# A change to a kernel

A Trainium2 kernel in raw Bass. Each change is traced through the code before it is run; then its result is given, and at the end why.

## The inputs

From the reference program:

~~~python
kernel_name = 'mk_decoder_preln_d1_seqx_r8_9d40ed'
~~~

The reference program's inputs, by name, type and shape:

~~~text
x: float32 [4, 512, 128]
ctx_1024: float32 [4, 77, 128]
L0_attn_w_norm_in: float32 [128]
L0_attn_conv_w: float32 [128, 4]
L0_attn_conv_b: float32 [128]
L0_attn_wq: float32 [128, 512]
L0_attn_wk: float32 [128, 512]
L0_attn_wv: float32 [128, 1024]
L0_attn_w_out: float32 [1024, 128]
L0_attn_w_spike: float32 [128, 512]
L0_attn_w_au: float32 [128, 64]
L0_attn_b_au: float32 [64]
L0_attn_w_ad: float32 [64, 512]
L0_attn_b_ad: float32 [512]
L0_attn_alpha_spike: float32 [1, 8, 64]
L0_attn_w_beta: float32 [128, 8]
L0_attn_b_beta: float32 [8]
L0_attn_beta_spike: float32 [1, 8, 64]
L0_attn_w_hn: float32 [8, 128]
L0_attn_w_u1: float32 [128, 64]
L0_attn_b_u1: float32 [64]
L0_attn_w_u2: float32 [64, 128]
L0_attn_b_u2: float32 [128]
L0_attn_w_ffn: float32 [128]
L0_attn_w_ff1: float32 [128, 512]
L0_attn_w_ff3: float32 [128, 512]
L0_attn_w_ff2: float32 [512, 128]
L0_xattn_Wq: float32 [128, 1024]
L0_xattn_bq: float32 [1024]
L0_xattn_Wk: float32 [128, 1024]
L0_xattn_bk: float32 [1024]
L0_xattn_Wv: float32 [128, 1024]
L0_xattn_bv: float32 [1024]
L0_xattn_Wo: float32 [1024, 128]
L0_xattn_bo: float32 [128]
L0_xattn_ln_gamma: float32 [128]
L0_xattn_ln_beta: float32 [128]
L0_ffn_k0: bool [256, 512]
L0_ffn_k1: bool [512, 512]
L0_ffn_k2: bool [512, 128]
L0_ffn_s0: float32 []
L0_ffn_s1: float32 []
L0_ffn_s2: float32 []
~~~

## The kernel

This version passes the check below. Parts that the changes do not touch are left out, as marked.

~~~python
from contextlib import ExitStack
import concourse.bass as bass
from concourse import mybir
P = 128
F32 = mybir.dt.float32
U32 = mybir.dt.uint32
U8 = mybir.dt.uint8
ACT = mybir.ActivationFunctionType
ALU = mybir.AluOpType
AX = mybir.AxisListType
VEC = {}
_at = 0
# ... lines 13 to 18 left out
NVEC = _at
def decoder_kernel(nc, x, ctx_in, vec_in, wq, wk, w_spike, wv, w_out, w_au, w_ad, w_beta, w_u1, w_u2,
                   w_ff1, w_ff3, w_ff2, Wq, Wk, Wv, Wo, k0, k1, k2, out):
    B, T, D = x.shape
    TOK = B * T
    NT = TOK // P
    DK, DV = 64, 128
    HP = wq.shape[1] // P
    C = 64
    NC = T // C
    LEVELS = 6
# ... lines 30 to 37 left out
    with ctx:
        def sb(name, shape, dt=F32):
            return ctx.enter_context(nc.sbuf_tensor(name, shape, dt))
        def sem(name):
            return ctx.enter_context(nc.semaphore(name))
        banks = ctx.enter_context(nc.psum_tensor("banks", [P, 8 * 512], F32))
        bank = [banks[:, 512 * i:512 * i + 512] for i in range(8)]
        qT = sb("qT", [P, HP, TOK])
        kT = sb("kT", [P, HP, TOK])
        gates = sb("gates", [P, 2, HP, TOK])
        aT, bT = gates[:, 0], gates[:, 1]
        zT = sb("zT", [P, TOK])
        hT = sb("hT", [P, TOK])
# ... lines 51 to 56 left out
        mask = sb("mask", [P, LEVELS, P])
        vec = sb("vec", [P, NVEC])
# ... lines 59 to 73 left out
        def v(name, i=0, rows=P):
            return vec[0:rows, VEC[name][0] + i:VEC[name][0] + i + 1]
# ... lines 76 to 79 left out
        auT_all = region([TOK])
# ... lines 81 to 83 left out
        NQK = 2 * HP
        GROUPS = 4
        ROWS = P // GROUPS
        NPAIR = T // P
        PAIR = T // NPAIR
# ... lines 89 to 100 left out
        sq_buf = region([NQK, T])
        nrm_at = used[0]
        nrm = region([T])
        nrm_e = region([T])
        pick = region([2 * ROWS + 2])
        rr, bh, bz, r2 = [region([NT]) for _ in range(4)]
        prologue_end = used[0]
        mom = sb("mom", [P, 6, NT])
        half = sb("half", [P, NT])
# ... lines 110 to 116 stand in the diff
        def in_pair(t, k):
# ... lines 118 to 123 stand in the diff
            return in_pair(kT[:, k], NPAIR - 2)
        def sig(k):
            return in_pair(qT[:, k % 2], NPAIR - 1)
        conv_diag = in_pair(qT[:, 2], NPAIR - 1)
        def by_batch(ps):
            return ps.rearrange("p (b t) -> p b t", b=B)
        def qk_dst(j, k):
# ... lines 131 to 137 stand in the diff
        sum_done, mean_ok, ss_ok = sem("sum_done"), sem("mean_ok"), sem("ss_ok")
        st, std_ok = sem("st"), sem("std_ok")
        cw_ok, hn_ok, zn_ok = sem("cw_ok"), sem("hn_ok"), sem("zn_ok")
        hn_mm, h0_ok, zn_mm, zT_ok = sem("hn_mm"), sem("h0_ok"), sem("zn_mm"), sem("zT_ok")
        conv_mm, sig_ok, h_ok = sem("conv_mm"), sem("sig_ok"), sem("h_ok")
        sd_mm, sd_ok = sem("sd_mm"), sem("sd_ok")
# ... lines 144 to 146 left out
        bc_mm, qk_ok = sem("bc_mm"), sem("qk_ok")
        charged, fired = sem("charged"), sem("fired")
        NQ_ALL = NQK * NPAIR
        NSD = HP * NPAIR
# ... lines 151 to 157 left out
        def charge(ve, t):
# ... lines 159 to 161 left out
            ve.scalar_tensor_tensor(mem[:, :, t], neg_mem, -0.9, mem[:, :, t], ALU.mult, ALU.add).then_inc(charged, 1)
# ... lines 163 to 174 left out
        spare_at = [HP * TOK]
# ... lines 176 to 178 left out
        beta_ring = spare_region([2, HP, TOK // NC])
        EA = spare_region([3, LEVELS + 1, HP, C])
# ... lines 181 to 185 left out
        Z = region([LEVELS - 1, HP, C])
        X = region([HP, C])
        assert used[0] <= au_at
        used[0] = au_at
        KS = region([2, HP, C])
        tot_two = [[None] + [region([HP, C >> l]) for l in range(1, LEVELS)] for _ in range(2)]
# ... lines 192 to 208 left out
        late_mask = region([LEVELS, W])
# ... lines 210 to 246 left out
        NKQ = LEVELS + 1
        NKS = LEVELS
        NTOT = LEVELS - 1
        NINV = LEVELS - 1
        NX = NINV - 1
        NZERO = 6
        NFOLD = LEVELS + 1
# ... lines 254 to 290 left out
            def at_scan(i):
                return i * QUARTER if HP <= i < GATES else None
            for i in range(-3, ROUNDS + 1):
                body(*[at_round(i + k) for k in (-1, 0, 1, 2, 3)], at_gate(i + 7), at_gate(i + 6),
                     at_scan(i + 11), i + 3 if i < -1 else None)
        with nc.Block() as block:
# ... lines 297 to 305 stand in the diff
                                 (wau_sb, w_au), (wad_sb[0:R], w_ad.rearrange("d (a n) -> d a n", a=HP)),
                                 (wbeta_sb, w_beta),
                                 (wv_sb[:, :, :, :], wv.rearrange("d (a b n) -> d a b n", a=HP, b=2)),
                                 (wu1_sb[:, :], w_u1), (wu2_sb[:, :], w_u2)):
                    sp.dma_start(dst, src).then_inc(w_loaded, 16)
                sp.wait_ge(beta_mm, GATES)
                sp.dma_start(ctx_sb, ctx_in.rearrange("b s d -> s b d")).then_inc(ctx_ld, 16)
                sp.dma_start(wout_sb, w_out.rearrange("(h v) d -> v h d", v=DV)).then_inc(wout_ld, 16)
            @block.gpsimd
            def _(gp):
# ... lines 316 to 331 left out
                def keep_late(l):
                    L = 1 << l
                    late = mask[:, l, :].rearrange("p (j s t) -> p j s t", s=2, t=L)[:, :, 1, :]
                    gp.memset(late, 1.0).then_inc(masks, 1)
                    gp.wait_ge(masks, 2 + 3 * l + 1)
                    keep_block(late, 2 * L, P // (2 * L), L, L, 2 + 3 * l + 1)
                def scales(first, n, done):
                    cols = slice(first * B, (first + n) * B)
                    gp.wait_ge(mean_ok, first + n)
                    gp.wait_ge(ss_ok, first + n)
                    gp.tensor_scalar(spread_eps[:, cols], square_sum[:, cols], 1.0 / D, 1e-5, ALU.mult, ALU.add)\
                        .then_inc(st, 1)
                    gp.wait_ge(st, done + 1)
                    gp.tensor_tensor(inv_std[:, cols], spread_eps[:, cols], half[:, cols], ALU.pow).then_inc(st, 1)
                    gp.wait_ge(st, done + 2)
                    gp.tensor_tensor(total[:, cols], square_sum[:, cols], inv_std[:, cols], ALU.mult).then_inc(st, 1)
                    gp.wait_ge(st, done + 3)
                    gp.tensor_tensor(total[:, cols], total[:, cols], inv_std[:, cols], ALU.mult).then_inc(st, 1)
                    gp.wait_ge(st, done + 4)
                    gp.tensor_scalar(spread_eps[:, cols], total[:, cols], 1.0 / D, 1e-6, ALU.mult, ALU.add)\
                        .then_inc(st, 1)
                    gp.wait_ge(st, done + 5)
                    gp.tensor_tensor(r2[:, cols], spread_eps[:, cols], half[:, cols], ALU.pow).then_inc(st, 1)
                    gp.wait_ge(st, done + 6)
                    gp.tensor_tensor(rr[:, cols], inv_std[:, cols], r2[:, cols], ALU.mult).then_inc(st, 1)
                    gp.wait_ge(st, done + 7)
# ... lines 358 to 367 stand in the diff
                gp.memset(auT_all[R:P], 0.0).then_inc(padded, 1)
                gp.wait_ge(padded, 2)
                scales(1, NPAIR - 1, 7)
                gp.memset(pick, 0.0).then_inc(pick_ok, 1)
                gp.wait_ge(pick_ok, 1)
                for par in range(2):
# ... lines 374 to 382 left out
                gp.wait_ge(h_ok, NPAIR)
                gp.memset(Z, 0.0).then_inc(zeroed, 1)
                gp.wait_ge(ss_mm, 2 * NPAIR)
# ... lines 386 to 388 left out
                def keys(n):
# ... lines 390 to 392 left out
                    gp.wait_ge(qk_ok, NQK * (n.c // 2 + 1))
# ... lines 394 to 413 left out
                def root(n):
                    gp.wait_ge(o_sq, n.it + 1)
                    gp.tensor_tensor(ms[:, 0, :], ms[:, 0, :], ms[:, 3, :], ALU.add).then_inc(ms_ok, 1)
                    gp.wait_ge(ms_ok, n.it + 1)
                    gp.tensor_tensor(ms[:, 1, :], ms[:, 0, :], ms[:, 2, :], ALU.pow).then_inc(rr_ok, 1)
                def body(prev, cur, nxt, aft, aft2, gate, gate_old, scan, ramp):
                    if prev:
                        root(prev)
                    if aft2:
                        keys(aft2)
                        products(aft2)
                rounds(body)
            @block.vector
# ... lines 427 to 433 stand in the diff
                    ve.wait_ge(sig_ok, k + 1)
                    ve.scalar_tensor_tensor(in_pair(hT[:, :], k), by_batch(bank[k % 2]), v("conv_b"), sig(k), ALU.add, ALU.mult)\
                        .then_inc(h_ok, 1)
                def keep_au(k):
                    ve.wait_ge(au_sg, k + 1)
                    ve.scalar_tensor_tensor(in_pair(auT, k), by_batch(bank[AU_BANK][0:R, :]), v("b_au", 0, R),
                                            by_batch(au_sig[:, k % 2]), ALU.add, ALU.mult).then_inc(au_ok, 1)
# ... lines 441 to 445 left out
                def invert(n):
# ... lines 447 to 449 left out
                    ve.tensor_scalar(nrm_e, nrm, 1e-6, None, ALU.add).then_inc(nrm_add, 1)
                    ve.wait_ge(nrm_add, n + 1)
                    ve.reciprocal(nrm_e, nrm_e).then_inc(nrm_inv, 1)
                def scale(k, j):
                    ve.wait_ge(bc_mm, 2 * k + j // GROUPS + 1)
                    ve.wait_ge(raw_ok, k * NQK + j + 1)
                    ve.tensor_tensor(qk_dst(j, k), qk_dst(j, k), by_batch(bank[spread_bank(k, j % GROUPS)]), ALU.mult)\
                        .then_inc(qk_ok, 1)
                def four_scales(k, h):
                    for g in range(GROUPS):
                        scale(k, GROUPS * h + g)
# ... lines 461 to 466 left out
                def scale_query(n):
                    ve.tensor_tensor(KQ[:, n.four, 1], qT[:, :, n.tok], aT[:, :, n.tok], ALU.mult).then_inc(kq_ok, 1)
                def prefix(n, l):
                    ve.wait_ge(lvl_mm, n.it * LEVELS + l + 1)
# ... lines 471 to 481 left out
                def suffix(n, l):
                    first = first_half(KS[:, n.two], l)
                    ve.wait_ge(lvl_mm, n.it * LEVELS + l + 1)
# ... lines 485 to 491 left out
                    ve.tensor_tensor(first, first, by, ALU.mult).then_inc(ks_ok, 1)
                def diagonal(n):
# ... lines 494 to 496 left out
                    ve.tensor_tensor(EA[:, n.three, LEVELS], diag_out, eye.unsqueeze(1).broadcast_to([P, HP, C]), ALU.mult)\
                        .then_inc(aq_ok, 1)
                    ve.wait_ge(aq_ok, n.it + 1)
                def keep(n, l):
                    late = late_mask[:, l].rearrange("p (j t) -> p j t", t=1 << l).bitcast(U32).unsqueeze(1).unsqueeze(1)\
                        .broadcast_to([P, 2, HP, W >> l, 1 << l])
                    pair = EA[:, n.three].rearrange("p e a t -> p e (a t)")[:, l:LEVELS + 1:LEVELS - l]
                    kept = pair.rearrange("p x (a j s t) -> p x a j s t", a=HP, s=2, t=1 << l)[:, :, :, :, 1]
                    if l:
                        ve.wait_ge(e_ok, n.it * LEVELS + l)
                    ve.copy_predicated(kept, late, level_out(l).rearrange("p a x j t -> p x a j t")).then_inc(e_ok, 1)
                def add_x(n, l):
                    ve.wait_ge(x_mm, n.it * NX + l)
                    at_ = first_half(X, l)
                    ve.tensor_tensor(at_, at_, packed(psZX, l), ALU.add).then_inc(x_ok, 1)
                def add_xt(n, l):
                    ve.wait_ge(xt_mm, n.it * NINV + l)
                    at_ = second_half(XT[:, n.two], l)
                    ve.tensor_tensor(at_, at_, packed(psXT, l), ALU.add).then_inc(xt_ok, 1)
                def update(n, half):
# ... lines 517 to 519 left out
                    ve.tensor_tensor(state[:, n.b, heads, :], state[:, n.b, heads, :], value_out[:, heads], ALU.add)\
# ... lines 521 to 527 left out
                def drive(g):
# ... lines 529 to 532 left out
                    ve.scalar_tensor_tensor(zal, spk[:, g.two], v("alpha_spike", g.hp), psG[:, 0:B * C],
                                            ALU.mult, ALU.add).then_inc(zal_ok, 1)
# ... lines 535 to 554 left out
                def body(prev, cur, nxt, aft, aft2, gate, gate_old, scan, ramp):
                    for l in range(1, NINV + 1):
                        h = 6 * (l - 1)
                        if ramp == 0 and l != 3:
                            four_scales(1 + l // 4, (l % 4) // 2 if l < 4 else l - 4)
                        if ramp == 1 and l < 3:
# ... lines 561 to 595 left out
                        suffix(aft2, 0)
                    spike(scan, 6 * NINV + 1)
                    if aft2:
                        diagonal(aft2)
                        keep(aft2, 0)
                    if cur and cur.it == ROUNDS - 2:
                        scale_out()
# ... lines 603 to 609 stand in the diff
                for hp in range(HP):
                    ve.tensor_scalar(bspike_bd[:, hp, :], bdones[:, :], v("beta_spike", hp), None, ALU.mult)\
                        .then_inc(gate_w, 1)
                ve.wait_ge(masks, 2 + 3 * LEVELS)
                for l in range(LEVELS):
                    halves = mask[:, l, :].rearrange("p (x j s t) -> p x j s t", x=2, s=2, t=1 << l)[:, :, :, 1, :]
                    ve.tensor_tensor(late_mask[:, l].rearrange("p (j t) -> p j t", t=1 << l), halves[:, 0], halves[:, 1],
                                     ALU.add).then_inc(folded, 1)
                ve.wait_ge(eye_ok, 1)
                ve.tensor_tensor(eye, ident[:, 0:C], ident[:, C:2 * C], ALU.add).then_inc(folded, 1)
                ve.wait_ge(folded, NFOLD)
                first = [Gate(g) for g in range(HP)]
# ... lines 622 to 637 left out
                spikes(first[0])
                invert(0)
                drive(first[0])
                spikes(first[1])
                done = scan_to(2, done)
                alpha(first[0])
                for j in range(3):
                    scale(0, j)
                done = scan_to(1, done)
                beta(first[0])
                scale(0, 3)
                done = scan_to(2, done)
                drive(first[1])
                spikes(first[2])
                done = scan_to(2, done)
                alpha(first[1])
                for j in range(4, 7):
                    scale(0, j)
                done = scan_to(1, done)
                beta(first[1])
                scale(0, 7)
                done = scan_to(2, done)
                drive(first[2])
                spikes(first[3])
                done = scan_to(2, done)
                alpha(first[2])
                done = scan_to(5, done)
                beta(first[2])
                done = scan_to(4, done)
                drive(first[3])
                done = scan_to(2, done)
                alpha(first[3])
# ... lines 670 to 673 left out
            def _(pe):
                def turn_in(k):
                    pe.wait_ge(hn_ok, k + 1)
                    if k >= 2:
                        pe.wait_ge(h0_ok, k - 1)
                    for b in range(B):
                        last = pe.transpose(bank[6 + k % 2][:, b * PAIR:(b + 1) * PAIR], hn(k)[:, b], ident[:, :])
# ... lines 681 to 687 stand in the diff
                        last = pe.transpose(bank[6 + k % 2][:, b * PAIR:(b + 1) * PAIR], zn(k)[:, b], ident[:, :])
                    last.then_inc(zn_mm, 1)
                def convolve(k):
                    pe.wait_ge(h0_ok, k + 1)
                    if k == 0:
                        pe.wait_ge(consts, 6)
                        pe.wait_ge(cw_ok, PAD + 1)
                    if k >= 2:
                        pe.wait_ge(h_ok, k - 1)
                    for j in range(PAD + 1):
                        last = pe.matmul(bank[k % 2][:, :], conv_diag[:, j, :], h0T[:, :, k * PAIR + j:k * PAIR + j + PAIR],
                                         start=j == 0, stop=j == PAD)
                    last.then_inc(conv_mm, 1)
                def drive_in(n):
# ... lines 702 to 707 stand in the diff
                        .then_inc(sd_mm, 1)
                def gate_in(k):
                    pe.wait_ge(h_ok, k + 1)
                    pe.wait_ge(sd_ok, HP)
                    if k:
                        pe.wait_ge(au_ok, k)
                    pe.matmul(bank[AU_BANK][0:R, :], wau_sb[:, :], in_pair(hT[:, :], k), start=True, stop=True).then_inc(au_mm, 1)
                def project(n, count=1):
                    for m in range(n, n + count):
                        k, j = m // NQK, m % NQK
                        if m < 2:
                            pe.wait_ge(sd_ok, m + 1)
                        else:
                            pe.wait_ge(sq_ok, m - 1)
                        pe.wait_ge(h_ok, k + 1)
                        pe.matmul(bank[project_bank(m)][:, :], (wq_sb if j < HP else wk_sb)[:, j % HP, :], in_pair(hT[:, :], k),
                                  start=True, stop=True).then_inc(qk_mm, 1)
                def sum_squares(k, h):
                    pe.wait_ge(sq_ok, k * NQK + GROUPS * h + GROUPS)
# ... lines 727 to 731 left out
                    at = ROWS - norm_row(k, h)
                    for g, rows in enumerate(group_rows):
                        last = pe.matmul(bank[SS_BANK][rows, :], pick[:, at:at + ROWS], sq_buf[:, GROUPS * h + g, :],
                                         start=k <= 1 and h == 0, stop=k in (0, NPAIR - 1) and h == 1, skip_group_check=True)
                    last.then_inc(ss_mm, 1)
                def spread_norm(k, h):
# ... lines 738 to 745 stand in the diff
                        pe.wait_ge(qk_ok, k * NQK + GROUPS * h)
                    at = DK * norm_row(k, h)
                    for g, rows in enumerate(group_rows):
                        last = pe.matmul(bank[spread_bank(k, g)][:, :], spread[rows, at:at + 2 * DK],
                                         nrm_e[rows, :], start=True, stop=True)
                    last.then_inc(bc_mm, 1)
                def level(n, l):
                    if n.it == 0 and l == 0:
# ... lines 754 to 756 left out
                        pe.wait_ge(sd_ok, NSD)
                        pe.wait_ge(qk_ok, NQK)
# ... lines 759 to 763 left out
                    if n.it or l:
                        pe.wait_ge(e_ok, n.it * LEVELS + l)
                    if l == 0:
                        for head in crossed:
                            (rows, hp), (to, a) = from_head(*head), to_time(*head)
                            pe.matmul(diag_out[to, a], KS[rows, n.two, hp], qT[rows, hp, n.tok],
# ... lines 770 to 776 left out
                def turn_start(n):
                    if n.it == 0:
                        pe.wait_ge(sd_ok, NSD)
# ... lines 780 to 794 left out
                def make_z(n, l):
                    pe.wait_ge(e_ok, n.it * LEVELS + l + 1)
                    if n.it == 0 and l == 1:
                        pe.wait_ge(qk_ok, NQ_ALL)
# ... lines 799 to 802 left out
                    for hp in range(HP):
                        for rows in head_rows:
                            last = pe.matmul(packed(psZX, l)[rows, hp], EA[rows, n.three, l, hp], first_half(X, l)[rows, hp],
# ... lines 806 to 861 left out
                def spike_sums(g):
                    pe.wait_ge(spk_ok, g.n + 1)
                    if g.n == 0:
                        pe.wait_ge(au_ok, NPAIR)
                        pe.wait_ge(padded, 2)
                    if g.n:
                        pe.wait_ge(beta_ok, g.n)
                    pe.matmul(psG[:, 0:B * C], wad_sb[:, g.hp, :], g.tokens(auT_all), start=True, stop=True)
                    pe.matmul(psG[:, B * C:2 * B * C], bdones[:, :], spk[:, g.two], start=True, stop=True)\
                        .then_inc(ab_mm, 1)
                def beta_sums(g):
                    pe.wait_ge(alpha_ok, g.n + 1)
                    if g.n == 0:
                        pe.wait_ge(gate_w, 1 + HP)
                    pe.matmul(psG[:, 0:B * C], wbeta_rep[:, g.hp].rearrange("p a b -> p (a b)"), g.tokens(hT[:, :]),
                              start=True, stop=False, skip_group_check=True)
                    pe.matmul(psG[:, 0:B * C], bspike_bd[:, g.hp, :], spk[:, g.two],
                              start=False, stop=True, skip_group_check=True).then_inc(beta_mm, 1)
                def read_chunk(n):
                    pe.wait_ge(e_ok, (n.it + 1) * LEVELS)
                    pe.wait_ge(o_old, n.it + 1)
                    pe.wait_ge(u_ok, n.it + 1)
                    for hp in range(HP):
                        for rows in head_rows:
                            last = pe.matmul(o_out[rows, hp], EA[rows, n.three, LEVELS, hp], U[rows, hp, :],
# ... lines 887 to 896 left out
                def turn_out(n):
                    pe.wait_ge(on_ok, n.it + 1)
                    for a in range(HP):
                        last = pe.transpose(turned[:, a, :], On[:, a, :], ident[:, :])
                    last.then_inc(yout_mm, 1)
                def body(prev, cur, nxt, aft, aft2, gate, gate_old, scan, ramp):
# ... lines 903 to 908 stand in the diff
                            make_z(nxt, l)
                        if l == 1 and gate_old:
                            beta_sums(gate_old)
                        if l == 2 and nxt:
                            turn_ks(nxt)
                        if cur:
# ... lines 915 to 932 left out
                        if l == 3 and gate:
                            spike_sums(gate)
                    if aft:
                        turn_start(aft)
                    if cur:
                        read_chunk(cur)
                    if aft2:
# ... lines 940 to 949 stand in the diff
                gate_in(0)
                project(0, 2)
                turn_in(1)
                convolve(1)
                project(2, 2)
                turn_in(2)
                gate_in(1)
                convolve(2)
                project(4, 2)
                turn_in(3)
                convolve(3)
                gate_in(2)
                project(6, 2)
# ... lines 963 to 999 stand in the diff
                def square_rows(k):
# ... lines 1001 to 1012 stand in the diff
                    ac.wait_ge(folded, NFOLD)
                    for g, rows in enumerate(group_rows):
                        last = ac.copy(spread[rows].rearrange("p (r d) -> p r d", d=DK),
                                       ident[rows, ROWS * g:ROWS * g + NROW].unsqueeze(2).broadcast_to([ROWS, NROW, DK]))
                    last.then_inc(spread_ok, 1)
                def normal(k):
# ... lines 1019 to 1031 stand in the diff
                    ac.wait_ge(hn_mm, k + 1)
                    ac.activation(in_pair_padded(k), by_batch(bank[6 + k % 2]), ACT.Copy, scale=v("w_norm")).then_inc(h0_ok, 1)
                def in_pair_padded(k):
                    return h0T[:, :, PAD + k * PAIR:PAD + (k + 1) * PAIR]
                def keep_z(k):
                    ac.wait_ge(zn_mm, k + 1)
                    ac.copy(in_pair(zT[:, :], k), by_batch(bank[6 + k % 2])).then_inc(zT_ok, 1)
                def soft_conv(k):
                    ac.wait_ge(conv_mm, k + 1)
                    if k >= 2:
                        ac.wait_ge(h_ok, k - 1)
                    ac.activation(sig(k), by_batch(bank[k % 2]), ACT.Sigmoid, bias=v("conv_b")).then_inc(sig_ok, 1)
                def keep_drive(n):
                    ac.wait_ge(sd_mm, n + 1)
                    ac.mul(in_pair(aT[:, n % HP], n // HP), by_batch(bank[drive_bank(n)]), 2.0).then_inc(sd_ok, 1)
                def soft_au(k):
                    ac.wait_ge(au_mm, k + 1)
                    if k >= 2:
                        ac.wait_ge(au_ok, k - 1)
                    ac.activation(au_sig[:, k % 2], bank[AU_BANK][0:R, :], ACT.Sigmoid, bias=v("b_au", 0, R)).then_inc(au_sg, 1)
                def keep_qk(n, count=1):
# ... lines 1053 to 1059 stand in the diff
                            ac.wait_ge(ss_mm, 2 * (k - 1) + j // GROUPS + 1)
                        ac.activation(sq_buf[:, j, :], bank[project_bank(m)][:, :], ACT.Square).then_inc(sq_ok, 1)
                def norm_root(n):
                    ac.wait_ge(ss_mm, (2, 2 * NPAIR)[n])
                    if n:
                        ac.wait_ge(nrm_add, n)
                    ac.activation(nrm, bank[SS_BANK][:, :], ACT.Sqrt).then_inc(nrm_ok, 1)
# ... lines 1067 to 1069 left out
                def start_xt(n):
# ... lines 1071 to 1073 left out
                    ac.wait_ge(e_ok, n.it * LEVELS + 1)
# ... lines 1075 to 1077 left out
                def copy_start(n):
                    ac.wait_ge(x0_mm, n.it + 1)
                    ac.copy(X, x0_out).then_inc(x0_ok, 1)
# ... lines 1081 to 1083 left out
                def fade(n):
                    ac.wait_ge(dec_ok, n.it + 1)
                    ac.wait_ge(o_old, n.it + 1)
                    for hp in range(HP):
                        last = ac.activation(state[:, n.b, hp, :], state[:, n.b, hp, :], ACT.Copy,
                                             scale=decay[:, n.b, hp:hp + 1])
# ... lines 1090 to 1096 left out
                def square(n, a):
# ... lines 1098 to 1102 left out
                    done = ac.activation(On[:, a, :], o_out[:, a], ACT.Square, scale=DV ** -0.5,
# ... lines 1104 to 1106 left out
                def normalise(n):
                    ac.wait_ge(rr_ok, n.it + 1)
                    for a in range(HP):
                        last = ac.activation(On[:, a, :], o_out[:, a], ACT.Copy, scale=ms[:, 1, a:a + 1])
                    last.then_inc(on_ok, 1)
                def soft_alpha(g):
                    ac.wait_ge(zal_ok, g.n + 1)
                    if g.n:
                        ac.wait_ge(alpha_ok, g.n)
                    ac.activation(al0, zal, ACT.Sigmoid, bias=v("b_ad", g.hp)).then_inc(al0_ok, 1)
                def soft_beta(g):
                    ac.wait_ge(beta_mm, g.n + 1)
                    if g.n:
                        ac.wait_ge(beta_ok, g.n)
                    ac.activation(be0, psG[:, 0:B * C], ACT.Sigmoid, bias=v("b_beta", g.hp)).then_inc(be0_ok, 1)
                def keep_out(n):
                    ac.wait_ge(yout_mm, n.it + 1)
                    for par, dst in enumerate((qT, kT)):
                        ac.copy(dst[:, :, n.tok].rearrange("p (x s) t -> p s x t", s=2),
                                turned[:, 2 * par:2 * par + 2].rearrange("p s (x t) -> p s x t", x=2))\
# ... lines 1127 to 1132 stand in the diff
                            soft_beta(gate_old)
                        if l == 1 and prev:
                            square(prev, 0)
                            square(prev, 1)
                        if l == 2 and nxt:
                            keep_ks(nxt)
# ... lines 1139 to 1153 left out
                        if l == 5 and gate:
                            soft_alpha(gate)
                    if aft:
                        copy_start(aft)
                first = [Gate(g) for g in range(HP)]
                ac.wait_ge(consts, 2)
                ac.activation(nrm[:, 0:1], half[:, 0:1], ACT.Sigmoid)
                square_rows(0)
                square_rows(1)
                square_rows(2)
                taps()
# ... lines 1165 to 1170 stand in the diff
                    keep_drive(n)
                normal(1)
                soft_au(0)
                keep_qk(0, 2)
                keep_h0(1)
                normal(2)
                soft_conv(1)
                keep_qk(2, 2)
                keep_h0(2)
                normal(3)
                soft_au(1)
                soft_conv(2)
                keep_qk(4, 2)
                keep_h0(3)
                soft_conv(3)
# ... lines 1186 to 1217 stand in the diff
        late_at, used[0] = [0], rows_start
        def late_region(shape):
            return region(shape, late, late_at)
        wff1_sb = late_region([FT * P])
        wff3_sb = late_region([FT * P])
        wff2_sb = late_region([FT, D])
# ... lines 1224 to 1235 left out
        NTB = T // P
# ... lines 1237 to 1246 left out
        sq, cen, gate, y1, n0, x1, n1 = [region([T]) for _ in range(7)]
        y_t = region([T])
        sga, sgb, x2, n3 = [late_region([T]) for _ in range(4)]
# ... lines 1250 to 1260 left out
        def H1(b):
            return qT[:, :, row(b)]
# ... lines 1263 to 1273 left out
        ff2_mm, x1_ok, x_in = sem("ff2_mm"), sem("x1_ok"), sem("x_in")
# ... lines 1275 to 1287 left out
        with nc.Block() as block:
            @block.sync
            def _(sp):
                for dst, src in ((wff1_sb, w_ff1), (wff3_sb, w_ff3),
# ... lines 1292 to 1298 left out
                    sp.dma_start(dst, src).then_inc(tw, 16)
                out_v = out.rearrange("b t d -> (b t) d").rearrange("(b n p) d -> b p n d", p=P, n=NTB)
                x_v = x.rearrange("b t d -> (b t) d").rearrange("(b n p) d -> b p n d", p=P, n=NTB)
                sp.dma_start(x_nat, x_v[0]).then_inc(x_in, 16)
                def store(b):
                    sp.wait_ge(row_out, b + 1)
                    sp.dma_start(out_v[b], y_t.rearrange("p (n d) -> p n d", n=NTB)).then_inc(kept, 16)
                for b in range(B):
                    if b + 1 < B:
                        sp.wait_ge(x1_ok, b + 1)
                        sp.dma_start(x_nat, x_v[b + 1]).then_inc(x_in, 16)
# ... lines 1310 to 1312 left out
                sp.wait_ge(kept, 16 * B)
            @block.gpsimd
            def _(gp):
                gp.memset(KB, 0.0).then_inc(kb_zero, 1)
                gp.wait_ge(tw, TW_SIGN)
                gp.tensor_scalar(w0_sb, k0_sb, 2.0, -1.0, ALU.mult, ALU.add).then_inc(signs, 1)
                gp.tensor_scalar(w1_sb, k1_sb, 2.0, -1.0, ALU.mult, ALU.add).then_inc(signs, 1)
                gp.tensor_scalar(w2_sb, k2_sb, 2.0, -1.0, ALU.mult, ALU.add).then_inc(signs, 1)
# ... lines 1321 to 1341 left out
            def _(pe):
# ... lines 1343 to 1365 left out
                def front_out(b, heads):
                    for h in heads:
                        last = pe.matmul(bank[4][:, :], wout_sb[:, h, :], (qT, kT)[h % 2][:, h // 2, row(b)],
# ... lines 1369 to 1399 left out
                def feed_forward(b):
# ... lines 1401 to 1415 left out
                    pe.wait_ge(x_in, b * 16 + 16)
# ... lines 1417 to 1482 left out
                def turn_over(n, ps):
                    for _ in range(n):
# ... lines 1485 to 1598 left out
            def _(ac):
                def square(src, b, k):
                    if b or k:
                        ac.wait_ge(n_mm, b * NORMS + k)
                    ac.activation(sq, src, ACT.Square).then_inc(n_sq, 1)
# ... lines 1604 to 1612 left out
                def front_sig(b):
                    ac.wait_ge(u1_mm, b + 1)
                    ac.activation(u1_gate, bank[5][0:R, :], ACT.Sigmoid, bias=v("b_u1", 0, R)).then_inc(u1_sig, 1)
                def front_gate(b):
# ... lines 1617 to 1619 left out
                    ac.activation(gate, bank[5][:, :], ACT.Sigmoid, bias=v("b_u2")).then_inc(gate_ok, 1)
                def keep_first(b, f):
                    ac.wait_ge(h1_mm, b * F2 + f + 1)
                    ac.activation(H1(b)[:, f, :], bank[(6, 7, 0, 1)[f]][:, :], ACT.Relu, scale=s0x2).then_inc(h1_ok, 1)
                def keep_second(b, f):
                    ac.wait_ge(h2_mm, b * F2 + f + 1)
                    ac.activation(H2(b)[:, f, :], bank[3 if f else 1][:, :], ACT.Relu, scale=s1x2).then_inc(h2_ok, 1)
# ... lines 1627 to 1634 left out
                def keep_keys(b):
                    ac.wait_ge(kb_mm, b + 1)
                    for j in range(2):
                        for par in range(2):
                            rows = slice(DK * par, DK * par + DK)
                            for a in range(4):
                                last = ac.activation(KB[rows, 4 * j + a, par, :],
                                                     bank[j][rows, a * S:(a + 1) * S], ACT.Identity,
                                                     bias=vec[rows, VEC["bk"][0] + 4 * j + a:VEC["bk"][0] + 4 * j + a + 1])
# ... lines 1644 to 1648 left out
                def exponent(b, n):
                    ac.wait_ge(sub_done, (b * NTB + n) * 3 + 3)
                    ac.activation(PR[:, n % 2], PR[:, n % 2], ACT.Exp, scale=DK ** -0.5).then_inc(exp_ok, 1)
# ... lines 1652 to 1658 left out
                def keep_weighed(b, n):
                    ac.wait_ge(weigh_mm, b * NTB + n + 1)
                    for j in range(2 if n + 1 < NTB else 1):
                        for a in range(4):
                            last = ac.activation(XO[:, 4 * j + a, n * P:(n + 1) * P],
                                                 (bank[2], bank[7])[j][:, a * P:(a + 1) * P], ACT.Identity,
                                                 bias=v("bv", 4 * j + a))
# ... lines 1666 to 1672 left out
                for b in range(B + 1):
# ... lines 1674 to 1700 left out
                    if now:
# ... lines 1702 to 1704 left out
                        for a in range(XP):
                            ac.wait_ge(q2_mm, b * XP + a + 1)
                            ac.activation(Q2[:, a, :], bank[4 + a % 3][:, :], ACT.Identity, bias=v("bq", a)).then_inc(q2_ok, 1)
# ... lines 1708 to 1728 left out
            def _(ve):
                def factors(b, k):
                    ve.wait_ge(n_mm, b * NORMS + k + 1)
                    ve.tensor_scalar(stat[:, 0], bank[3][:, 0:NTB], EPS[k], None, ALU.add).then_inc(n_eps, 1)
# ... lines 1733 to 1735 left out
                def front_act(b):
                    ve.wait_ge(u1_sig, b + 1)
                    ve.scalar_tensor_tensor(u1_act, bank[5][0:R, :], v("b_u1", 0, R), u1_gate,
                                            ALU.add, ALU.mult).then_inc(u1_ok, 1)
                def front_y1(b):
# ... lines 1741 to 1744 left out
                    ve.tensor_tensor(y1, gate, zT[:, row(b)], ALU.add).then_inc(y1_ok, 1)
                def add_attention(b):
                    ve.wait_ge(wo_mm, b + 1)
                    ve.scalar_tensor_tensor(ao, bank[0][:, :], v("bo"), n1, ALU.add, ALU.add).then_inc(wo_ok, 1)
                def after_attention(b):
# ... lines 1750 to 1755 left out
                    ve.scalar_tensor_tensor(x2, n2, v("ln_beta"), x1, ALU.add, ALU.add).then_inc(x2_ok, 1)
                    factors(b, 3)
                    ve.tensor_tensor(n3, cen, bank[3][:, :], ALU.mult).then_inc(n_out, 1)
                def feed_forward(b):
# ... lines 1760 to 1768 left out
                    ve.tensor_tensor(x1, y1, bank[0][:, :], ALU.add).then_inc(x1_ok, 1)
                    factors(b, 1)
                    ve.tensor_tensor(n1, cen, bank[3][:, :], ALU.mult).then_inc(n_out, 1)
                def less_max(b, n):
# ... lines 1773 to 1775 left out
                    for j, (a0, na) in enumerate(NP3):
# ... lines 1777 to 1779 left out
                        ve.tensor_reduce(smx[:, n % 2, 0, heads], ps, AX.X, ALU.max).then_inc(mx_ok, 1)
# ... lines 1781 to 1784 left out
                def inverse_sum(b, n):
                    i = b * NTB + n
                    ve.wait_ge(exp_ok, i + 1)
                    ve.tensor_reduce(smx[:, n % 2, 1, :], PR[:, n % 2], AX.X, ALU.add).then_inc(sum_ok, 1)
# ... lines 1789 to 1797 left out
                def keep_weighed_late(b):
                    ve.wait_ge(weigh_mm, (b + 1) * NTB)
                    for a in range(4):
                        last = ve.tensor_scalar(XO[:, 4 + a, (NTB - 1) * P:], bank[7][:, a * P:(a + 1) * P],
                                                v("bv", 4 + a), None, ALU.add)
                    last.then_inc(xo_late, 1)
                def keep_y(b):
                    ve.wait_ge(h3_mm, b + 1)
                    ve.scalar_tensor_tensor(sga, bank[3][:, :], v("s2"), x2, ALU.mult, ALU.add).then_inc(y_ok, 1)
# ... lines 1807 to 1854 left out
def kernel(**inputs):
# ... lines 1856 to 1859 left out
    arrays = {"x": a["x"], "ctx": a["ctx_1024"], "vec": pack_vectors(a, np)}
# ... lines 1861 to 1874 left out
~~~

## The check

Each version is built for the chip and then run in the instruction-level simulator with its race detector on. The run must end, and the outputs must be finite and agree with the reference within bounds. A version can fail by a data race, a semaphore race, a deadlock, NaN or inf, wrong values, a read of memory that it has not written, or a refusal by the build. The simulator fills memory that was never written with NaN and refuses most reads of bytes that still belong to an earlier tile.

## Change 1, to the kernel above

~~~diff
--- before.py
+++ after.py
@@ -110,7 +110,6 @@
         total, neg_mean, square_sum, spread_eps, inv_std = [mom[:, i, :] for i in (0, 1, 2, 3, 5)]
         neg_mem = mom[:, 4, 0:HP * B]
         mem = aT.rearrange("p a (b t) -> p (a b) t", b=B)
-        xn = bT.rearrange("p a t -> p (a t)")[:, 0:TOK].rearrange("p (n d) -> p n d", n=NT)
         NROW = 4 * (NPAIR - 1)
         spread = mask[:, :, :].rearrange("p l t -> p (l t)")
         assert NROW * DK == LEVELS * P
@@ -118,6 +117,8 @@
             return t.rearrange("p (b t) -> p b t", b=B)[:, :, k * PAIR:(k + 1) * PAIR]
         def of_pair(t, k):
             return t[:, k * B:(k + 1) * B]
+        def x_in(k):
+            return in_pair(qT[:, k], NPAIR - 2)
         def hn(k):
             return in_pair(kT[:, k], NPAIR - 1)
         def zn(k):
@@ -131,7 +132,7 @@
             return in_pair((qT if j < HP else kT)[:, j % HP], k)
         def norm_row(k, h):
             return 2 * (2 * (k % (NPAIR - 1)) + h)
-        w_loaded = sem("w_loaded")
+        w_loaded, vec_in_ok = sem("w_loaded"), sem("vec_in_ok")
         x_loaded = [sem(f"x_loaded{k}") for k in range(NPAIR)]
         consts, eye_ok, padded, gate_w = sem("consts"), sem("eye_ok"), sem("padded"), sem("gate_w")
         masks, pick_ok, spread_ok = sem("masks"), sem("pick_ok"), sem("spread_ok")
@@ -297,9 +298,10 @@
             @block.sync
             def _(sp):
                 x_v = x.rearrange("b (k p) d -> k p b d", p=P)
-                for k in range(NPAIR):
-                    sp.dma_start(of_pair(xn, k), x_v[k]).then_inc(x_loaded[k], 16)
-                sp.dma_start(vec[:, :], vec_in).then_inc(w_loaded, 16)
+                sp.dma_start(x_in(0), x_v[0]).then_inc(x_loaded[0], 16)
+                sp.dma_start(vec[:, :], vec_in).then_inc(vec_in_ok, 16)
+                for k in range(1, NPAIR):
+                    sp.dma_start(x_in(k), x_v[k]).then_inc(x_loaded[k], 16)
                 for dst, src in ((wsp_sb, w_spike.rearrange("d (a n) -> d a n", a=HP)),
                                  (wq_sb, wq.rearrange("d (a n) -> d a n", a=HP)),
                                  (wk_sb, wk.rearrange("d (a n) -> d a n", a=HP)),
@@ -358,10 +360,9 @@
                     gp.tensor_tensor(bh[:, cols], neg_mean[:, cols], rr[:, cols], ALU.mult).then_inc(std_ok, 1)
                     gp.tensor_tensor(bz[:, cols], neg_mean[:, cols], inv_std[:, cols], ALU.mult).then_inc(std_ok, 1)
                 keep_block(bdones[:, :].rearrange("p (a t) -> p a t", a=2), C, 2, C, C, 0)
-                for l in range(LEVELS - 1):
+                scales(0, 1, 0)
+                for l in range(LEVELS):
                     keep_late(l)
-                scales(0, 1, 0)
-                keep_late(LEVELS - 1)
                 gp.wait_ge(masks, 2 + 3 * LEVELS)
                 gp.memset(wad_sb[R:P], 0.0).then_inc(padded, 1)
                 gp.wait_ge(padded, 1)
@@ -427,7 +428,7 @@
             def _(ve):
                 def row_sums(k):
                     ve.wait_ge(x_loaded[k], 16)
-                    ve.tensor_reduce(of_pair(total, k), of_pair(xn, k), AX.X, ALU.add).then_inc(sum_done, 1)
+                    ve.tensor_reduce(of_pair(total, k), x_in(k), AX.X, ALU.add).then_inc(sum_done, 1)
                     ve.wait_ge(sum_done, k + 1)
                     ve.tensor_scalar(of_pair(neg_mean, k), of_pair(total, k), -1.0 / D, None, ALU.mult).then_inc(mean_ok, 1)
                 def keep_h(k):
@@ -603,7 +604,8 @@
                 for k in range(NPAIR):
                     row_sums(k)
                 ve.memset(neg_mem, 0.0).then_inc(fired, 1)
-                ve.wait_ge(w_loaded, 16 * 10)
+                ve.wait_ge(vec_in_ok, 16)
+                ve.wait_ge(w_loaded, 16 * 9)
                 ve.tensor_copy(wbeta_rep, wbeta_sb.rearrange("p (a b) -> p a b", b=2).unsqueeze(3)
                                .broadcast_to([P, HP, 2, DK])).then_inc(gate_w, 1)
                 ve.wait_ge(masks, 2)
@@ -681,7 +683,7 @@
                     last.then_inc(hn_mm, 1)
                 def turn_z(k):
                     pe.wait_ge(zn_ok, k + 1)
-                    pe.wait_ge(h0_ok, NPAIR)
+                    pe.wait_ge(qk_ok, NQK)
                     if k >= 2:
                         pe.wait_ge(zT_ok, k - 1)
                     for b in range(B):
@@ -702,6 +704,7 @@
                     pe.wait_ge(h_ok, n // HP + 1)
                     if n >= HP:
                         pe.wait_ge(qk_ok, NQK)
+                        pe.wait_ge(zT_ok, NPAIR)
                         if n >= HP + 2:
                             pe.wait_ge(sd_ok, n - 1)
                     pe.matmul(bank[drive_bank(n)][:, :], wsp_sb[:, n % HP, :], in_pair(hT[:, :], n // HP), start=True, stop=True)\
@@ -738,8 +741,10 @@
                     pe.wait_ge(nrm_inv, 1 + (k > 0))
                     if k == 0:
                         pe.wait_ge(spread_ok, 1)
+                        pe.wait_ge(h0_ok, NPAIR)
+                        pe.wait_ge(h_ok, NPAIR)
+                    else:
                         pe.wait_ge(zT_ok, NPAIR)
-                        pe.wait_ge(h_ok, NPAIR)
                     pe.wait_ge(nrm_ok, 1 + (k > 0))
                     pe.wait_ge(sq_ok, NQ_ALL if k else NQK)
                     if k or h:
@@ -903,6 +908,8 @@
                     for l in range(1, NINV + 1):
                         if ramp == 0 and l != 3:
                             spread_norm(1 + l // 4, (l % 4) // 2 if l < 4 else l - 4)
+                            drive_in(2 * HP + 2 * (l - 1 - l // 4))
+                            drive_in(2 * HP + 2 * (l - 1 - l // 4) + 1)
                         if ramp == 1 and l < 3:
                             spread_norm(3, l - 1)
                         if nxt:
@@ -940,10 +947,10 @@
                         level(aft2, 0)
                 first = [Gate(g) for g in range(HP)]
                 pe.wait_ge(eye_ok, 1)
-                for _ in range(9):
+                for _ in range(7):
                     pe.matmul(bank[0][:, :], ident[:, :], ident[:, :].unsqueeze(1).broadcast_to([P, B, P]), start=True, stop=True)
                 turn_in(0)
-                pe.wait_ge(w_loaded, 16 * 10)
+                pe.wait_ge(w_loaded, 16 * 9)
                 convolve(0)
                 for n in range(HP):
                     drive_in(n)
@@ -963,37 +970,36 @@
                 sum_squares(0, 0)
                 gate_in(3)
                 sum_squares(0, 1)
-                for k in range(NPAIR):
-                    turn_z(k)
-                project(8, 4)
+                project(8, 2)
                 spike_sums(first[0])
+                project(10, 1)
                 spread_norm(0, 0)
-                project(12, 1)
                 beta_sums(first[0])
-                project(13, 2)
+                project(11, 2)
                 spike_sums(first[1])
                 spread_norm(0, 1)
-                project(15, 1)
+                project(13, 1)
+                beta_sums(first[1])
                 sum_squares(1, 0)
-                beta_sums(first[1])
+                project(14, 2)
+                spike_sums(first[2])
+                turn_z(0)
+                turn_z(1)
+                beta_sums(first[2])
                 sum_squares(1, 1)
-                project(16, 2)
-                spike_sums(first[2])
-                project(18, 2)
-                beta_sums(first[2])
-                project(20, 3)
+                turn_z(2)
+                turn_z(3)
                 spike_sums(first[3])
+                project(16, 5)
                 sum_squares(2, 0)
-                project(23, 2)
+                project(21, 4)
                 sum_squares(2, 1)
                 project(25, 5)
                 sum_squares(3, 0)
                 project(30, 2)
-                drive_in(HP)
-                drive_in(HP + 1)
+                for n in range(HP, 2 * HP):
+                    drive_in(n)
                 sum_squares(3, 1)
-                for n in range(HP + 2, NSD):
-                    drive_in(n)
                 rounds(body)
             @block.scalar
             def _(ac):
@@ -1001,12 +1007,12 @@
                     ac.wait_ge(mean_ok, k + 1)
                     for b in range(B):
                         col = slice(k * B + b, k * B + b + 1)
-                        last = ac.activation(hn(k)[:, b], of_pair(xn, k)[:, b], ACT.Square, bias=neg_mean[:, col],
+                        last = ac.activation(hn(k)[:, b], x_in(k)[:, b], ACT.Square, bias=neg_mean[:, col],
                                              accum_out=square_sum[:, col])
                     last.then_inc(ss_ok, 1)
                 def taps():
                     ac.wait_ge(eye_ok, 1)
-                    ac.wait_ge(w_loaded, 16 * 10)
+                    ac.wait_ge(vec_in_ok, 16)
                     for j in range(PAD + 1):
                         ac.activation(conv_diag[:, j, :], ident[:, :], ACT.Copy, scale=v("conv_w", j)).then_inc(cw_ok, 1)
                 def stairs():
@@ -1019,13 +1025,13 @@
                     ac.wait_ge(std_ok, 2 if k == 0 else 4)
                     for b in range(B):
                         col = slice(k * B + b, k * B + b + 1)
-                        last = ac.activation(hn(k)[:, b], of_pair(xn, k)[:, b], ACT.Identity, bias=bh[:, col], scale=rr[:, col])
+                        last = ac.activation(hn(k)[:, b], x_in(k)[:, b], ACT.Identity, bias=bh[:, col], scale=rr[:, col])
                     last.then_inc(hn_ok, 1)
                 def centred(k):
                     ac.wait_ge(std_ok, 2 if k == 0 else 4)
                     for b in range(B):
                         col = slice(k * B + b, k * B + b + 1)
-                        last = ac.activation(zn(k)[:, b], of_pair(xn, k)[:, b], ACT.Identity, bias=bz[:, col],
+                        last = ac.activation(zn(k)[:, b], x_in(k)[:, b], ACT.Identity, bias=bz[:, col],
                                              scale=inv_std[:, col])
                     last.then_inc(zn_ok, 1)
                 def keep_h0(k):
@@ -1053,7 +1059,7 @@
                     for m in range(n, n + count):
                         k, j = m // NQK, m % NQK
                         ac.wait_ge(qk_mm, m + 1)
-                        if k and j >= HP:
+                        if k >= 2 and j >= HP:
                             ac.wait_ge(zn_mm, NPAIR)
                         ac.copy(qk_dst(j, k), by_batch(bank[project_bank(m)])).then_inc(raw_ok, 1)
                         if k:
@@ -1127,6 +1133,9 @@
                             .then_inc(yout_ok, 1)
                 def body(prev, cur, nxt, aft, aft2, gate, gate_old, scan, ramp):
                     for l in range(1, NINV + 1):
+                        if ramp == 0 and l != 3:
+                            keep_drive(2 * HP + 2 * (l - 1 - l // 4))
+                            keep_drive(2 * HP + 2 * (l - 1 - l // 4) + 1)
                         if nxt:
                             copy_z(nxt, l)
                         if l == 1 and gate_old:
@@ -1165,6 +1174,7 @@
                 normal(0)
                 square_rows(3)
                 keep_h0(0)
+                centred(0)
                 stairs()
                 soft_conv(0)
                 for n in range(HP):
@@ -1186,32 +1196,29 @@
                 soft_au(2)
                 keep_qk(6, 2)
                 soft_au(3)
+                centred(1)
                 norm_root(0)
-                centred(0)
-                centred(1)
+                keep_qk(8, 2)
+                soft_alpha(first[0])
+                keep_qk(10, 1)
+                soft_beta(first[0])
+                keep_qk(11, 2)
+                soft_alpha(first[1])
+                keep_qk(13, 1)
+                soft_beta(first[1])
+                keep_qk(14, 2)
+                soft_alpha(first[2])
+                centred(2)
                 keep_z(0)
-                centred(2)
+                soft_beta(first[2])
+                centred(3)
                 keep_z(1)
-                centred(3)
                 keep_z(2)
+                soft_alpha(first[3])
                 keep_z(3)
-                keep_qk(8, 4)
-                soft_alpha(first[0])
-                keep_qk(12, 1)
-                soft_beta(first[0])
-                keep_qk(13, 2)
-                soft_alpha(first[1])
-                keep_qk(15, 1)
-                soft_beta(first[1])
-                keep_qk(16, 2)
-                soft_alpha(first[2])
-                keep_qk(18, 2)
-                soft_beta(first[2])
-                keep_qk(20, 3)
-                soft_alpha(first[3])
-                keep_qk(23, 9)
+                keep_qk(16, 16)
                 norm_root(1)
-                for n in range(HP, NSD):
+                for n in range(HP, 2 * HP):
                     keep_drive(n)
                 rounds(body)
         late = gates[:, :, :, :].rearrange("p g a t -> p (g a t)")
~~~

### Trace

1. Hunks in order.
   - `xn` (in `bT`) goes. `x_in(k)` = pair `NPAIR - 2` of `qT[:, k]` replaces it.
   - A new semaphore `vec_in_ok` appears. The sync queue loads x0, then `vec`, then x1 to x3.
   - GpSimd runs `scales(0, 1, 0)` before all six `keep_late`.
   - VectorE: `row_sums` reads `x_in`, then waits on `vec_in_ok` 16 and `w_loaded` 144.
   - TensorE: `turn_z` waits on `qk_ok` instead of `h0_ok`. `drive_in(n >= HP)` adds `zT_ok`. `spread_norm` waits on `h0_ok`/`h_ok` for k = 0 and on `zT_ok` otherwise.
   - TensorE rounds: ramp 0 gains two `drive_in` per level. The warm-up goes from 9 to 7. The prologue is reordered, and `drive_in` HP..2HP-1 now all stand before `sum_squares(3, 1)`.
   - ScalarE: `x_in` operands, `vec_in_ok` in `taps`, the `zn_mm` wait only for k >= 2, ramp 0 `keep_drive` pairs, a reordered prologue, and only `keep_drive` HP..2HP-1 after `norm_root(1)`.

2. Sizes. The prologue projects m = 0..31 and `NQ_ALL = NQK * NPAIR`. VectorE scales j = 0..7 for pair 0, so NQK = 8, HP = 4 and NPAIR = 4. A bank of 512 columns holds B pairs of 128, so B = 4. NSD = HP * NPAIR = 16.

3. Does the name `x_in` clash? `ff2_mm, x1_ok, x_in = sem(...)` rebinds it later in the same function. That line stands after the first `with nc.Block()` closes, and the second block uses the semaphore. Every call of the helper printed is in the first block, so the function is still bound if bodies are traced by block exit.

4. Are the new x bytes legal and safe? `x_in(k)` is [128, 4, 128], the same shape as `x_v[k]`. Its columns are pair 2 of `qT[:, k]`, whereas `sig` and `conv_diag` are in pair 3. The next printed writers are `keep_qk` m = 16..19. The last readers are `centred(k)` on ScalarE. `project(16, 5)` follows `turn_z(3)`, which waits `zn_ok` 4, so `qk_mm` 17 implies all four `centred` completed. The VectorE read of x precedes `mean_ok`, on which ScalarE waits. This holds.

5. `zn` is `kT` pair 2, while `keep_qk` for k = 1 writes `kT` pair 1. Dropping the `zn_mm` wait there exposes nothing. From m = 20 on, the wait on `zn_mm` 4 still covers the write.

6. `w_loaded`: nine tensors remain in the list (wsp, wq, wk, wau, wad, wbeta, wv, wu1, wu2), so 144 is the full count. Reads of `vec` on ScalarE come after `taps`, which waits for its own semaphore at the full 16. The DMA rule that only the full count means landed data is kept.

7. Banks 6 and 7. `spread_norm(0, 0)` waits `h0_ok` 4 on the same TensorE queue before any `turn_z`. `turn_z(0)` waits `qk_ok` 8, after which the pair 0 spreads have been read. Can VectorE reach 8? `scale(0, 7)` needs `bc_mm` 2 and follows `beta(first[1])`. Both `spread_norm(0, 1)` and `beta_sums(first[1])` are issued before `turn_z(0)`, so it does. `spread_bank` and `drive_bank` are in left-out lines.

8. Sums of squares in the new order. `sum_squares(1, 0)` needs `sq_ok` 12 and m = 13 is issued before it. `sum_squares(1, 1)` needs 16 and m = 15 is issued before it. `keep_qk` m = 16 needs `ss_mm` 3, and m = 20 needs 4; both are issued before `project(16, 5)`. m = 24 needs `ss_mm` 5, from `sum_squares(2, 0)`, which is ahead of it. m = 28 needs 6, from `sum_squares(2, 1)`, ahead of `project(25, 5)`. The middle of the prologue moves.

9. The end of the prologue on TensorE: `sum_squares(3, 0)`, `project(30, 2)`, `drive_in(4)`, `drive_in(5)`, `drive_in(6)`, `drive_in(7)`, `sum_squares(3, 1)`. What does each drive wait for?
   - n = 4: `h_ok` 2, `qk_ok` 8, `zT_ok` 4. All are reachable.
   - n = 5: the same.
   - n = 6: `if n >= HP + 2: pe.wait_ge(sd_ok, n - 1)`, so `sd_ok` must reach 5.
   
   The first `keep_drive` loop, `range(HP)`, gives `sd_ok` = 4. The fifth increment is `keep_drive(4)`.

10. Where does `keep_drive(4)` stand on ScalarE? The order is `keep_qk(16, 16)`, `norm_root(1)`, then `for n in range(HP, 2 * HP): keep_drive(n)`. `norm_root(1)` begins with `ac.wait_ge(ss_mm, (2, 2 * NPAIR)[n])`, which is `ss_mm` >= 8. Each `sum_squares` call increments `ss_mm` once, through `last.then_inc(ss_mm, 1)`. Calls (0,0) to (3,0) make 7. The eighth is `sum_squares(3, 1)`, behind `drive_in(6)` and `drive_in(7)` on TensorE.

11. Does anything break the cycle? TensorE's sequencer stands at the `sd_ok` >= 5 wait with `sd_ok` 4. ScalarE stands at the `ss_mm` >= 8 wait with `ss_mm` 7. The only printed increment of `sd_ok` is in `keep_drive`, and the ramp 0 calls stand later still. The removed order issued only `drive_in(HP)` and `drive_in(HP + 1)`, which skip the `sd_ok` wait, before `sum_squares(3, 1)`. The new loop pulls n = 6 and 7 in front. The cycle is closed on every schedule.

12. The ramp 0 drives for completeness: l = 1, 2, 4, 5 give n = 8,9 / 10,11 / 12,13 / 14,15, matching `keep_drive` level by level. `drive_in(10)` needs `sd_ok` 9, from l = 1. These would be consistent, though whether `charge` waits for a later `sd_ok` is in left-out lines. They are never reached.

13. Weighing. The operand moves, load counts and bank hand-overs traced show no fault met before the end of the prologue. The certain fault is the mutual wait between `drive_in(6)` (`sd_ok` 5) and `norm_root(1)` (`ss_mm` 8). The forecast is a hang, with the VectorE and GpSimd streams then starving behind it.

Verdict before the run: it deadlocks (chance of passing: 3 in 100).

### Result

The version deadlocked.

~~~text
DeadlockException: Deadlock detected!
simulate(): machine quiescent with 10 timeline(s) still parked — deadlock:
  Core 0: PE waits for ACT, ACT waits for PE.
  Core 0: PE is stuck at I-6415 (Matmult, kernel.py:710): sd_ok (Sem129) is 4 and must be >= 5. ACT I-16495 (Activation, kernel.py:1052) would add 1, but comes 3 instructions after I-16492, where ACT is stuck; 11 more instructions would add to it.
  Core 0: ACT is stuck at I-16492 (EventSemaphore, just before kernel.py:1072): ss_mm (Sem136) is 7 and must be >= 8. PE I-6425 (Matmult, kernel.py:737) would add 1, but comes 7 instructions after I-6415, where PE is stuck.
  Core 0: PL is stuck at I-172 (Memset, kernel.py:387): ss_mm (Sem136) is 7 and must be >= 8. PE I-6425 (Matmult, kernel.py:737) would add 1, but comes 7 instructions after I-6415, where PE is stuck.
  Core 0: SP is stuck at I-67 (DMACopy, kernel.py:314): beta_mm (Sem180) is 3 and must be >= 32. PE I-6447 (Matmult, kernel.py:883) would add 1, but comes 21 instructions after I-6415, where PE is stuck; 28 more instructions would add to it.
  Core 0: DVE is stuck at I-1535 (EventSemaphore, just before kernel.py:451): nrm_ok (Sem137) is 1 and must be >= 2. ACT I-16493 (Activation, kernel.py:1072) would add 1, but comes 2 instructions after I-16492, where ACT is stuck.
~~~

## Trying a fix

Steps 9 to 11 found this fault. TensorE is stuck in `drive_in(6)` with `sd_ok` 4 of 5, and ScalarE in `norm_root(1)` with `ss_mm` 7 of 8. The repair must issue `sum_squares(3, 1)` before the first drive that needs `keep_drive(4)`.

~~~diff
--- before.py
+++ after.py
@@ -998,7 +998,9 @@
                 sum_squares(3, 0)
                 project(30, 2)
-                for n in range(HP, 2 * HP):
+                for n in range(HP, HP + 2):
                     drive_in(n)
                 sum_squares(3, 1)
+                for n in range(HP + 2, 2 * HP):
+                    drive_in(n)
                 rounds(body)
             @block.scalar
~~~

The eighth `ss_mm` no longer stands behind an `sd_ok` wait, so `norm_root(1)` finishes and `keep_drive(4)` and `keep_drive(5)` release drives 6 and 7. The totals stay the same. The ramp 0 drives now run for the first time: their pairs match level by level, and the next `sd_ok` 16 wait printed is in `level`, after the loop. The left-out waits of `charge` and the left-out bank choices could still hide a second fault, but a pass is likely. Chance of passing: 77 in 100.

The patched version passed the check.

The run confirms the cure; the patched version was not run on a chip. It keeps the regrouped prologue, only placing drives 6 and 7 behind `sum_squares(3, 1)`, and gives up their earlier issue. "No longer stands behind an `sd_ok` wait" is too wide: `gate_in` before it still holds `pe.wait_ge(sd_ok, HP)`, which the first four `keep_drive` calls meet. "Must" is too strict: issuing `keep_drive(4)` and `keep_drive(5)` before `norm_root(1)` on ScalarE would also break this cycle (not run). The forecast's doubts about `charge` and the banks rested on left-out lines.

## Why change 1 failed

The deciding rule comes from the code: two in-order streams stop for good when each waits for an increment that lies later in the other. Before the change, of the drives from `HP` on, only `drive_in(HP)` and `drive_in(HP + 1)`, which skip the `sd_ok` wait in `drive_in`, stood in front of `sum_squares(3, 1)`. The Trainium skill's page "Debugging Trainium Hangs" names unsatisfiable semaphore waits as a cause, so a chip would hang too (not run).

The trace in hindsight. The forecast was right, and steps 9 to 11 decided it. Step 7 rested on left-out lines for `spread_bank` and `drive_bank`, and step 12 left open a possible `sd_ok` wait in `charge`; the patched version ran through the ramp 0 drives and passed, so neither hid a fault that the check finds. Step 3 hedged on when block bodies are traced; the first run got as far as the late prologue, so the helper name `x_in` was bound. The patched version keeps the moved x loads, the nine-load count, the later `turn_z` calls and the ramp 0 drives, and the check found no fault in them together.

To carry over. When calls are moved or regrouped on an engine, check each call's waits, conditional ones included, against the other engines' issue order: the increment that a wait needs must not stand behind a wait for something that this engine issues only after its own wait.
